# A change to a kernel

A Trainium2 kernel in raw Bass. Each change is traced through the code before it is run; then its result is given, and at the end why.

## The inputs

From the reference program:

~~~python
kernel_name = 'mk_seq_postln_d2_jaxref_r8_f47c53'
~~~

The reference program's inputs, by name, type and shape:

~~~text
L0_attn_x: float32 [8, 1024, 128]
L0_attn_proj_local: float32 [128, 128]
L0_attn_proj_global: float32 [128, 128]
L0_attn_Wl_in: float32 [384, 128]
L0_attn_bl_in: float32 [384]
L0_attn_Wl_out: float32 [128, 128]
L0_attn_bl_out: float32 [128]
L0_attn_Wg_in: float32 [384, 128]
L0_attn_bg_in: float32 [384]
L0_attn_Wg_out: float32 [128, 128]
L0_attn_bg_out: float32 [128]
L0_attn_fusion_w: float32 [2]
L0_attn_ln_gamma: float32 [128]
L0_attn_ln_beta: float32 [128]
L0_ffn_W_r: float32 [128, 128]
L0_ffn_W_k: float32 [128, 128]
L0_ffn_W_v: float32 [128, 128]
L0_ffn_mu_r: float32 [128]
L0_ffn_mu_k: float32 [128]
L1_attn_Wq: float32 [128, 128]
L1_attn_bq: float32 [128]
L1_attn_Wk: float32 [128, 128]
L1_attn_bk: float32 [128]
L1_attn_Wv: float32 [128, 128]
L1_attn_bv: float32 [128]
L1_attn_Wo: float32 [128, 128]
L1_attn_bo: float32 [128]
L1_ffn_w1_w: float32 [512, 128]
L1_ffn_w1_s: float32 [512]
L1_ffn_w2_w: float32 [512, 128]
L1_ffn_w2_s: float32 [512]
L1_ffn_h1_w: float32 [512, 512]
L1_ffn_h1_s: float32 [512]
L1_ffn_h2_w: float32 [512, 512]
L1_ffn_h2_s: float32 [512]
L1_ffn_w3_w: float32 [128, 512]
L1_ffn_w3_s: float32 [128]
~~~

## The kernel

This version passes the check below. Parts that the changes do not touch are left out, as marked.

~~~python
from contextlib import ExitStack
import numpy as np
import concourse.bass as bass
from concourse import mybir
F32 = mybir.dt.float32
BF16 = mybir.dt.bfloat16
F16 = mybir.dt.float16
I32 = mybir.dt.int32
F32R = mybir.dt.float32r
ALU = mybir.AluOpType
ACT = mybir.ActivationFunctionType
AX = mybir.AxisListType
P = 128
BATCH, SEQ = 8, 1024
TILES = BATCH * SEQ // P
UNITS = 2 * TILES
PER_BATCH = SEQ // P
HEADS, HD = 16, 8
RING = 4
J = 4
G = HEADS // J
HIDDEN = 512
HC = HIDDEN // P
GT = 4
GROUPS = TILES // GT
NE = HD + 1
EPS = 1e-5
EPS_LINEAR = 1e-6
VP = 3
NV = VP * HD + 1
SHIFT = 4.875
SPLIT = [(0, 6), (6, 11), (11, 16)]
# ... lines 33 to 36 left out
PIECE = W4_END // BATCH
C_ID, C_UT, C_LT, C_ONE, C_TRI = 0, P, 2 * P, 3 * P, 4 * P
C_MQ = C_TRI + P
C_MK = C_MQ + J
C_MM = C_MK + G
C_END = C_MM + HEADS
# ... lines 43 to 56 left out
def wait(eng, sem, value):
    if not isinstance(value, int) or value > 0:
        eng.wait_ge(sem, value)
class Chain:
    def __init__(self, eng, sem):
        self.eng, self.sem, self.base, self.k, self.past = eng, sem, 0, 0, 0
    def __call__(self, ins):
        self.k += 1
        ins.then_inc(self.sem, 1)
        self.eng.wait_ge(self.sem, self.past + (self.base + self.k))
    def before(self, passed, links):
        self.base, self.k = self.base + self.k, 0
        self.past = passed * links
    def after(self, passes, links):
        assert self.k == links, (self.k, links)
        self.base, self.k, self.past = self.base + links * passes, 0, 0
def there(t, count=TILES):
    return not isinstance(t, int) or 0 <= t < count
def windows(eng, steps, chain=None, links=0):
    for w in (-1, 0, 1):
        steps(w, w % 2)
    with eng.Fori(1, TILES // 2 - 1) as n:
        if chain:
            chain.before(n - 1, links)
        steps(2 * n, 0)
        steps(2 * n + 1, 1)
    if chain:
        chain.after(TILES // 2 - 2, links)
    for w in range(TILES - 2, TILES + 2):
        steps(w, w % 2)
def tile_of(X, t):
    return X[:, bass.ds(t, 1), :].rearrange("p a n -> p (a n)")
def build(nc, a, out):
    with ExitStack() as ctx:
        def sb(name, shape, dt=F32):
            return ctx.enter_context(nc.sbuf_tensor(name, shape, dt))
        def sem(name):
            return ctx.enter_context(nc.semaphore(name))
        psum = [ctx.enter_context(nc.psum_tensor(f"bank{i}", [P, 512], F32)) for i in range(8)]
        X = sb("X", [P, TILES, P])
# ... lines 97 to 107 left out
        def load(name, shape, src):
            t = sb(name, shape)
            loads.append((t[:], src))
            return t
# ... lines 112 to 122 left out
        wrT = load("wrT", [P, P], a["wrT"])
        wkT = load("wkT", [P, P], a["wkT"])
        wvT = load("wvT", [P, P], a["wvT"])
        mu = load("mu", [P, 2], a["mu"])
        wqkvT = sb("wqkvT", [P, 3, P])
        bqkvo = sb("bqkvo", [P, 4, P])
# ... lines 129 to 136 left out
        lower_r = sb("lower_r", [P, P], F32R)
        w4h = sb("w4h", [P, W4_END], F32R)
        w4l = sb("w4l", [P, W4_END], F32R)
        low_any = sb("low_any", [P, BATCH])
        low_sum = sb("low_sum", [P, 1])
        low_count = sb("low_count", [1, 1])
# ... lines 143 to 145 left out
        setup_pe, setup_act, setup_dve = sem("setup_pe"), sem("setup_act"), sem("setup_dve")
        w4_in, w4_high, w4_ready = sem("w4_in"), sem("w4_high"), sem("w4_ready")
        low_counted, low_known = sem("low_counted"), sem("low_known")
        dve_own, pool_own, act_own = sem("dve_own"), sem("pool_own"), sem("act_own")
# ... lines 150 to 168 left out
        def st(name, shape, dt=F32):
            return own_stage.enter_context(nc.sbuf_tensor(name, shape, dt))
# ... lines 171 to 182 left out
        pr = [[probs[:, i, g, :].rearrange("p (j q) -> p j q", j=J) for g in range(G)] for i in range(2)]
        prh = st("prh", [P, 2, G, J * P], F16)
        prl = st("prl", [P, 2, G, J * P], F16)
        osum = [st(f"osum{i}", [P, HEADS, HD]) for i in range(2)]
        rec = [st(f"rec{i}", [P, HEADS]) for i in range(2)]
        on = [st(f"on{i}", [P, P]) for i in range(2)]
        onT = [st(f"onT{i}", [P, P]) for i in range(2)]
        fused = st("fused", [P, P])
        mv = st("mv", [P, GT, 2])
        mv2 = st("mv2", [P, GT, 2])
        rs2 = st("rs2", [P, GT])
        z1 = st("z1", [P, P])
        xT_in = sem("xT_in")
        qkv_done, qkv_read = sem("qkv_done"), sem("qkv_read")
        q_ready, k_ready, bf_ready = sem("q_ready"), sem("k_ready"), sem("bf_ready")
        v_ready, m_reduced, lo_ready = sem("v_ready"), sem("m_reduced"), [sem("lo_pool"), sem("lo_dve")]
        high_ready = sem("high_ready")
        mq_done, max_ready = sem("mq_done"), sem("max_ready")
        mT_done, mxT_ready = sem("mT_done"), sem("mxT_ready")
        s_done, probs_ready = sem("s_done"), sem("probs_ready")
        o_done, o_read, on_ready = sem("o_done"), sem("o_read"), sem("on_ready")
        oT_done, onT_ready = sem("oT_done"), sem("onT_ready")
        y_done, y_stats, y_read = sem("y_done"), sem("y_stats"), sem("y_read")
        z_ready, z_stats, x1_ready = sem("z_ready"), sem("z_stats"), sem("x1_ready")
        PJ, M, S, OB, TR, Y = psum[0], psum[1:3], psum[3:5], psum[5], psum[6], psum[7]
        own_stage.close()
        xs = [st(f"xs{h}", [P, 1 + GT * P]) for h in range(2)]
        xmix = [st(f"xmix{i}", [P, GT * P]) for i in range(2)]
        tmp = [st(f"tmp{i}", [P, GT * P]) for i in range(2)]
        ka = st("ka", [P, GT * P])
        th = st("th", [P, GT * P])
        w4 = st("w4", [P, W4_END])
        w4_loads = [(w4[:, W4_DOWN:W4_END].rearrange("p (c n) -> p c n", n=P), a["w3T"].rearrange("(c p) n -> p c n", p=P))]
        for n, at, rows in (("w1T", W4_UP, P), ("w2T", W4_UP + HIDDEN, P), ("h1T", W4_H1, HIDDEN), ("h2T", W4_H2, HIDDEN)):
            cols = slice(at, at + rows // P * HIDDEN)
            w4_loads.append((w4[:, cols].rearrange("p (c n) -> p c n", n=HIDDEN), a[n].rearrange("(c p) n -> p c n", p=P)))
        f_xg, f_tr, f_xs, f_mix, f_k, f_ka, f_r, f_th, f_v, f_z, f_stats, x2_ready = map(sem, (
            "f_xg", "f_tr", "f_xs", "f_mix", "f_k", "f_ka", "f_r", "f_th", "f_v", "f_z", "f_stats", "x2_ready"))
        own_stage.close()
        xg3 = [st(f"xg3{i}", [P, P]) for i in range(2)]
        xT3 = st("xT3", [P, P])
        relu3 = [st(f"relu3{i}", [P, 2, P]) for i in range(2)]
        ex3 = [st(f"ex3{i}", [P, 2, P]) for i in range(2)]
        va3 = [st(f"va3{i}", [P, HEADS, NE]) for i in range(2)]
        phi = [st(f"phi{i}", [P, 2, P]) for i in range(4)]
        kv = [st(f"kv{i}", [P, HEADS, NE, HD]) for i in range(2)]
        kvh = [st(f"kvh{i}", [P, HEADS, NE, HD], F32R) for i in range(2)]
        kvl = [st(f"kvl{i}", [P, HEADS, NE, HD], F32R) for i in range(2)]
        prod = st("prod", [P, HEADS, NE, HD])
        num = st("num", [P, HEADS, NE])
        rec3 = st("rec3", [P, HEADS])
        den3 = st("den3", [P, HEADS])
        o3 = st("o3", [P, P])
        oT3 = st("oT3", [P, P])
        z3 = [st(f"z3{i}", [P, P]) for i in range(2)]
# ... lines 238 to 256 left out
        def _(sp):
# ... lines 258 to 265 left out
            with sp.Fori(1, TILES) as w:
                sp.wait_ge(qkv_done, 2 * w)
                sp.dma_start(xTw[:], xT_win[:, bass.ds(w, 1), :].rearrange("p a n -> p (a n)")).then_inc(xT_in, 16)
            sp.wait_ge(x1_ready, TILES)
            for dst, src in w4_loads:
                sp.dma_start(dst, src).then_inc(w4_in, 16)
            with sp.Fori(0, GROUPS) as g:
                sp.wait_ge(x4_ready, g + 1)
                sp.dma_start(out_tok[:, bass.ds(g * GT, GT), :], X[:, bass.ds(g * GT, GT), :]).then_inc(stored, 16)
            sp.wait_ge(stored, 16 * GROUPS)
        @block.tensor
        def _(pe):
            pe.wait_ge(first_in, 16 * len(first_loads))
            for b in range(2):
                pe.matmul(psum[b][:, 0:3 * P], projT[b][:], winT[b][:], start=True, stop=True).then_inc(setup_pe, 1)
            pe.wait_ge(consts_ready, 1)
            def project(u, b):
                if b == 0:
                    pe.wait_ge(xT_in, 8 * u + 16)
                wait(pe, qkv_read, u)
                pe.matmul(PJ[:, 0:P], wcT[b][:, 0:P], xTw[:], start=True, stop=True)
                pe.matmul(PJ[:, P:2 * P], wcT[b][:, P:2 * P], xTw[:], start=True, stop=True)
                pe.matmul(PJ[:, 2 * P:3 * P], xTw[:], wcT[b][:, 2 * P:3 * P], start=True, stop=True).then_inc(qkv_done, 1)
            def max_scores(u, r, j):
                if j == 0:
                    pe.wait_ge(bf_ready, 2 * u + 2)
                wait(pe, m_reduced, J * u + j - 1)
                pe.matmul(M[j % 2][:], qxb[r][:, j, :], kzb[r][:].rearrange("p g k -> p (g k)"),
                          start=True, stop=True).then_inc(mq_done, 1)
            def turn_max(u, b):
                pe.wait_ge(max_ready, u + 1)
                wait(pe, onT_ready, u - 2)
                pe.transpose(TR[:].bitcast(BF16)[:, 0:P], mx[b][:], ident_b[:]).then_inc(mT_done, 1)
            def scores(u, b, r, g):
                if g == 0:
                    if isinstance(u, int) and u == 0:
                        pe.wait_ge(consts_ready, 2)
                    pe.wait_ge(mxT_ready, u + 1)
                wait(pe, high_ready, G * u + g - 1)
                s = S[g % 2][:]
                pe.matmul(s, kz[r][:, g, :], qx[r][:].rearrange("p j q -> p (j q)"), start=True, stop=False)
                for j in range(J):
                    pe.matmul(s[:, j * P:(j + 1) * P], pick_b[:, J * g + j, :], mxT[b][:], start=False, stop=False)
                pe.matmul(s, ident_b[:], tri_b[:].rearrange("p j q -> p (j q)"), start=False, stop=True).then_inc(s_done, 1)
            def values(u, b, g):
                if g == 0:
# ... lines 312 to 315 left out
                for j in range(J):
                    h = G * g + j
                    cols = slice(j * P, (j + 1) * P)
                    pe.matmul(OB[:, h * NV:(h + 1) * NV], prh[:, b, g, cols], vs[b][:, h, :], start=True, stop=False)
                    mm = pe.matmul(OB[:, h * NV:(h + 1) * NV], prl[:, b, g, cols], vs[b][:, h, :], start=False, stop=True)
                if g == G - 1:
                    mm.then_inc(o_done, 1)
            def turn_out(u, b):
                pe.wait_ge(on_ready, u + 1)
                pe.wait_ge(mxT_ready, u + 3 if there(u + 2, UNITS) else UNITS)
                wait(pe, onT_ready, u)
                pe.transpose(TR[:, 0:P], on[b][:], ident).then_inc(oT_done, 1)
            def out_project(w):
                pe.wait_ge(onT_ready, 2 * w + 2)
                wait(pe, y_read, w)
                pe.matmul(Y[:, 0:P], onT[0][:], wos[0][:], start=True, stop=False)
                pe.matmul(Y[:, 0:P], onT[1][:], wos[1][:], start=False, stop=True).then_inc(y_done, 1)
            def steps(w, i):
                for b in range(2):
# ... lines 335 to 348 left out
                        max_scores(u + 1, (r + 1) % RING, 2)
                    if before:
                        values(u - 1, 1 - b, 2)
                    if next_one:
                        max_scores(u + 1, (r + 1) % RING, 3)
                    if there(u + 2, UNITS):
                        project(u + 2, b)
                    if before:
                        values(u - 1, 1 - b, 3)
                    if here:
                        scores(u, b, r, 2)
                    if next_one:
                        turn_max(u + 1, 1 - b)
                    if here:
                        scores(u, b, r, 3)
                        values(u, b, 0)
                        values(u, b, 1)
            windows(pe, steps)
            K2, R2, V2, T2 = psum[0:4]
            pe.wait_ge(weights_in, 16 * len(loads))
            pe.wait_ge(x1_ready, TILES)
            def turn_x2(g):
                pe.wait_ge(f_xg, g + 1)
                wait(pe, f_xs, g)
                for t in range(GT):
                    mm = pe.transpose(T2[:, t * P:(t + 1) * P], xg[:, t * P:(t + 1) * P], ident)
                mm.then_inc(f_tr, 1)
            def shift_ffn(g, ahead=True):
                pe.wait_ge(f_mix, g + 1)
                wait(pe, f_ka, g)
                pe.matmul(K2[:], wkT[:], xmix[1][:], start=True, stop=True).then_inc(f_k, 1)
                wait(pe, f_th, g)
                for t in range(GT):
                    mm = pe.matmul(R2[:, t * P:(t + 1) * P], xmix[0][:, t * P:(t + 1) * P], wrT[:], start=True, stop=True)
                mm.then_inc(f_r, 1)
                if ahead:
                    turn_x2(g + 2)
                pe.wait_ge(f_ka, g + 1)
                wait(pe, f_z, g)
                for t in range(GT):
                    mm = pe.matmul(V2[:, t * P:(t + 1) * P], ka[:, t * P:(t + 1) * P], wvT[:], start=True, stop=True)
                mm.then_inc(f_v, 1)
            turn_x2(0)
            turn_x2(1)
            with pe.Fori(0, BATCH - 1) as n:
                shift_ffn(2 * n)
                shift_ffn(2 * n + 1)
            shift_ffn(GROUPS - 2, ahead=False)
            shift_ffn(GROUPS - 1, ahead=False)
            pe.wait_ge(w4_ready, BATCH + 1)
            pe.matmul(psum[7][:, 0:1], ones, low_sum[:], start=True, stop=True).then_inc(low_counted, 1)
            XT, QKV, SUMS, OT, Y3 = psum[0], psum[1], psum[2:5], psum[5], psum[6]
            pe.wait_ge(x2_ready, GROUPS)
            def turn_x3(t, k):
                pe.wait_ge(l_xg, t + 1)
                wait(pe, l_xT, t)
                pe.transpose(XT[:, 0:P], xg3[k % 2][:], ident).then_inc(l_tr, 1)
            def project3(t):
                pe.wait_ge(l_xT, t + 1)
                wait(pe, l_qread, t)
                pe.matmul(QKV[:, 0:3 * P], ones_b[:], b3[:, 0:3, :].rearrange("p c n -> p (c n)"), start=True, stop=False)
                pe.matmul(QKV[:, 0:3 * P], xT3[:], wqkvT[:].rearrange("p c n -> p (c n)"),
                          start=False, stop=True).then_inc(l_qkv, 1)
            def sums(k, part, matrix, start):
                lo, hi = SPLIT[part]
                for kvx in (kvh, kvl):
                    mm = pe.matmul(SUMS[part][:, 0:(hi - lo) * NE * HD], matrix[:],
                                   kvx[k % 2][:, lo:hi].rearrange("p h e d -> p (h e d)"),
                                   start=start and kvx is kvh, stop=True, skip_group_check=True)
                return mm
            def upto(t, k, part):
                if part != 1:
                    pe.wait_ge((l_kvl, None, l_kvl2)[part], t + 1)
                wait(pe, l_read, 3 * (t - 1) + part + 1)
                sums(k, part, upper_r, start=k == 0).then_inc(l_cum, 1)
            def behind(t, k, part):
                pe.wait_ge(l_read, 3 * t + part + 1)
                sums(k, part, lower_r, start=False)
            def turn_o3(t):
                pe.wait_ge(l_o, t + 1)
                wait(pe, l_oTs, t)
                pe.transpose(OT[:, 0:P], o3[:], ident).then_inc(l_oT, 1)
            def out_project3(t):
                pe.wait_ge(l_oTs, t + 1)
                wait(pe, l_yread, t)
                pe.matmul(Y3[:, 0:P], ones_b[:], b3[:, 3, :], start=True, stop=False)
                pe.matmul(Y3[:, 0:P], oT3[:], woT[:], start=False, stop=True).then_inc(l_y, 1)
            def batch3(n):
                for k in range(PER_BATCH):
# ... lines 438 to 463 left out
            pe.wait_ge(low_known, 1)
            def products(bank, pairs, parts, turned=False, ready=None):
                for c, (w, x) in enumerate(pairs):
                    if ready:
                        pe.wait_ge(ready[0], ready[1] + (c + 1))
                    for n, (i, j) in enumerate(parts):
                        ab = (x[j], w[i]) if turned else (w[i], x[j])
                        mm = pe.matmul(bank, *ab, start=c == 0 and n == 0, stop=c == len(pairs) - 1 and n == len(parts) - 1)
                return mm
            def turn_x4(g):
                pe.wait_ge(g_xg, g + 1)
                wait(pe, g_xT, g)
                for t in range(GT):
                    mm = pe.transpose(T4[:, t * P:(t + 1) * P], xg[:, t * P:(t + 1) * P], ident)
                mm.then_inc(g_tr, 1)
            def up(g, o, parts):
                if o == 0:
                    pe.wait_ge(g_xT, g + 1)
                wait(pe, g_gate, HC * g + o - 1)
                for at, bank, done in ((W4_UP, U4, g_u), (W4_UP + HIDDEN, V4, g_v)):
                    cols = slice(at + o * P, at + (o + 1) * P)
                    products(bank[o % 2][:], [((w4h[:, cols], w4l[:, cols]), (xTh[:], xTl[:]))], parts).then_inc(done, 1)
            def hidden(g, o, parts, at, high, low, ready, done, read, read_before):
                if o >= 2:
                    pe.wait_ge(read, HC * g + o - 1)
                else:
                    wait(pe, read_before, HC * (g - (done is g_l1)) + o + 3)
                pairs = []
                for c in range(HC):
                    cols = slice(at + c * HIDDEN + o * P, at + c * HIDDEN + (o + 1) * P)
                    pairs.append(((w4h[:, cols], w4l[:, cols]), (high[:, c, :], low[:, c, :])))
                products(L4[o % 2][:], pairs, parts, ready=(ready, HC * g) if o == 0 else None).then_inc(done, 1)
            def down(g, parts):
                pe.wait_ge(g_hc, HC * g + HC)
                wait(pe, g_yread, g)
                for t in range(GT):
                    ts, pairs = slice(t * P, (t + 1) * P), []
                    for c in range(HC):
                        cols = slice(W4_DOWN + c * P, W4_DOWN + (c + 1) * P)
                        pairs.append(((w4h[:, cols], w4l[:, cols]), (hch[:, c, ts], hcl[:, c, ts])))
                    mm = products(Y4[:, ts], pairs, parts, turned=True)
                mm.then_inc(g_y, 1)
            def steps(g, parts):
                ahead = there(g + 1, GROUPS)
# ... lines 508 to 519 left out
            def groups(parts):
                turn_x4(0)
                for o in range(HC):
                    up(0, o, parts)
                turn_x4(1)
                steps(0, parts)
                with pe.Fori(1, GROUPS - 2) as g:
                    steps(g, parts)
                steps(GROUPS - 2, parts)
                steps(GROUPS - 1, parts)
                down(GROUPS - 1, parts)
# ... lines 531 to 535 left out
        def _(act):
# ... lines 537 to 540 left out
            def exp_scores(u, b, g):
                act.wait_ge(s_done, G * u + g + 1)
                act.activation(probs[:, b, g, :], S[g % 2][:], ACT.Exp).then_inc(probs_ready, 1)
                act.activation(prh[:, b, g, :], S[g % 2][:], ACT.Exp).then_inc(high_ready, 1)
            def read_out(u, b):
                act.wait_ge(oT_done, u + 1)
                act.activation(onT[b][:], TR[:, 0:P], ACT.Copy).then_inc(onT_ready, 1)
            def round_qk(u, r):
                act.wait_ge(q_ready, u + 1)
                act.activation(qxb[r][:], qx[r][:], ACT.Copy).then_inc(bf_ready, 1)
                act.wait_ge(k_ready, u + 1)
                act.activation(kzb[r][:], kz[r][:], ACT.Copy).then_inc(bf_ready, 1)
# ... lines 553 to 570 left out
            def stage_x(g, turned, ready):
                wait(act, turned, g)
                act.activation(xg[:].rearrange("p (t n) -> p t n", t=GT), X[:, bass.ds(GT * g, GT), :], ACT.Copy).then_inc(ready, 1)
            def read_xT2(g, h):
                act.wait_ge(f_tr, g + 1)
                wait(act, f_mix, g - 1)
                if h:
                    act.activation(xs[1][:, 0:1], xs[0][:, GT * P:GT * P + 1], ACT.Copy)
                act.activation(xs[h][:, 1:1 + GT * P], T2[:], ACT.Copy).then_inc(f_xs, 1)
            def group2(g, h):
                act.wait_ge(f_k, g + 1)
                wait(act, f_v, g)
                own(act.activation(ka[:], K2[:], ACT.Relu))
                act.activation(ka[:], ka[:], ACT.Square).then_inc(f_ka, 1)
                if there(g + 2, GROUPS):
                    read_xT2(g + 2, h)
                if there(g + 3, GROUPS):
                    stage_x(g + 3, f_tr, f_xg)
                act.wait_ge(f_r, g + 1)
                wait(act, f_z, g)
                act.activation(th[:], R2[:], ACT.Tanh, scale=0.5).then_inc(f_th, 1)
            def split_w4(c):
                cols = bass.ds(c * PIECE, PIECE)
                act.activation(w4h[:, cols], w4[:, cols], ACT.Copy).then_inc(w4_high, 1)
            stage_x(0, f_tr, f_xg)
            read_xT2(0, 0)
# ... lines 597 to 614 left out
            XT, QKV, OT = psum[0], psum[1], psum[5]
            act.wait_ge(x2_ready, GROUPS)
            act.wait_ge(low_known, 1)
            def stage_x3(t, k):
                wait(act, l_tr, t - 1)
                act.activation(xg3[k % 2][:], tile_of(X, t), ACT.Copy).then_inc(l_xg, 1)
            def read_x3(t):
                act.wait_ge(l_tr, t + 1)
                wait(act, l_qkv, t)
                act.activation(xT3[:], XT[:, 0:P], ACT.Copy).then_inc(l_xT, 1)
            def features(t, k):
                act.wait_ge(l_qkv, t + 1)
                wait(act, l_phi, t - 1)
                wait(act, l_kv, t - 1)
                qk = QKV[:, 0:2 * P].rearrange("p (c n) -> p c n", c=2)
                act.activation(relu3[k % 2][:], qk, ACT.Relu)
                act.activation(ex3[k % 2][:], qk, ACT.Exp)
                act.activation(va3[k % 2][:, :, 0:HD], QKV[:, 2 * P:3 * P].rearrange("p (h d) -> p h d", d=HD),
                               ACT.Copy).then_inc(l_qread, 1)
            def round_kv(t, k):
                act.wait_ge(l_kv, t + 1)
                wait(act, l_cum, 3 * (t - 1) + 1)
                act.activation(kvh[k % 2][:], kv[k % 2][:], ACT.Copy).then_inc(l_kvh, 1)
            def read_o3(t):
                act.wait_ge(l_oT, t + 1)
                wait(act, l_y, t)
                act.activation(oT3[:], OT[:, 0:P], ACT.Copy).then_inc(l_oTs, 1)
# ... lines 642 to 672 left out
            def read_x4(g):
                act.wait_ge(g_tr, g + 1)
                act.activation(xTh[:], T4[:], ACT.Copy).then_inc(g_xTh, 1)
            def gate_tanh(g, o):
                act.wait_ge(g_u, HC * g + o + 1)
                wait(act, g_gate, HC * g + o - 1)
                act.activation(th4[o % 2][:], U4[o % 2][:], ACT.Tanh, scale=halfs[:, 0, o:o + 1]).then_inc(g_th, 1)
            def round_gated(g, o):
                act.wait_ge(g_gate, HC * g + o + 1)
                act.activation(hah[:, o, :], gated[o % 2][:], ACT.Copy).then_inc(g_hah, 1)
            def gelu(g, o, high, i, done, split, ready):
                act.wait_ge(done, HC * g + o + 1)
                wait(act, split, HC * g + o - 1)
                if o < 2:
                    wait(act, split_other(split), HC * (g - (split is g_hb)) + o + 3)
                scale = scol[:, i, o:o + 1]
                act.activation(hid[o % 2][:], L4[o % 2][:], ACT.Gelu, scale=scale)
                act.activation(high[:, o, :], L4[o % 2][:], ACT.Gelu, scale=scale).then_inc(ready, 1)
            def split_other(split):
                return g_hc if split is g_hb else g_hb
# ... lines 693 to 730 left out
        def _(dve):
# ... lines 732 to 740 left out
            link(dve.tensor_reduce(fsm[:, 0:1], fw[:], AX.X, ALU.max))
            dve.tensor_scalar(fsm[:, 2:4], fw[:], fsm[:, 0:1], None, ALU.subtract).then_inc(setup_dve, 1)
            dve.tensor_copy(ident_b[:], ident)
            dve.tensor_copy(tri_b[:], cst[:, C_TRI:C_TRI + P].unsqueeze(1).to_broadcast([P, J, P]))
# ... lines 745 to 758 left out
            def over(mask, n):
                return cst[:, mask:mask + n].unsqueeze(2).to_broadcast([P, n, P])
            def copies(bank, n):
                return bank.unsqueeze(1).to_broadcast([P, n, P])
            def read_qkv(u, b, r):
                dve.wait_ge(qkv_done, u + 1)
                wait(dve, v_ready, u - 1)
                dve.scalar_tensor_tensor(out=qx[r][:], in0=copies(PJ[:, 0:P], J), scalar=bq[b][:, 0:1],
                                         in1=over(C_MQ, J), op0=ALU.add, op1=ALU.mult).then_inc(q_ready, 1)
                dve.scalar_tensor_tensor(out=kz[r][:], in0=copies(PJ[:, P:2 * P], G), scalar=bq[b][:, 1:2],
                                         in1=over(C_MK, G), op0=ALU.add, op1=ALU.mult).then_inc(k_ready, 1)
                dve.tensor_tensor(v32[b][:], PJ[:, 2 * P:3 * P].rearrange("p (h d) -> p h d", d=HD),
                                  bv[b][:].rearrange("p (h d) -> p h d", d=HD), ALU.add).then_inc(qkv_read, 1)
            def reduce_max(u, b, j):
                dve.wait_ge(mq_done, J * u + j + 1)
                dve.tensor_reduce(m32[b][:, j, :], M[j % 2][:].rearrange("p (g k) -> p g k", g=G),
                                  AX.X, ALU.max, negate=True).then_inc(m_reduced, 1)
            def split_max(u, b):
                dve.wait_ge(m_reduced, J * u + J)
                m = m32[b][:].rearrange("p j g -> p g j")
                parts = mx[b][:].rearrange("p (g r) -> p g r", g=G)
                link(dve.tensor_copy(parts[:, :, 0:J], m))
                dve.tensor_tensor(parts[:, :, HD:HD + J], m, parts[:, :, 0:J], ALU.subtract).then_inc(max_ready, 1)
            def low_part(u, b, g):
                dve.wait_ge(high_ready, G * u + g + 1)
                dve.tensor_tensor(prl[:, b, g, :], probs[:, b, g, :], prh[:, b, g, :], ALU.subtract).then_inc(lo_ready[1], 1)
            def read_max(u, b):
                dve.wait_ge(mT_done, u + 1)
                dve.tensor_copy(mxT[b][:], TR[:].bitcast(BF16)[:, 0:P]).then_inc(mxT_ready, 1)
            def normalise(u, b):
                dve.wait_ge(o_done, u + 1)
                o = OB[:, 0:HEADS * NV].rearrange("p (h e) -> p h e", e=NV)
                dve.reciprocal(rec[b][:].unsqueeze(2), o[:, :, NV - 1:NV])
                dve.tensor_reduce(osum[b][:], o[:, :, 0:VP * HD].rearrange("p h (c d) -> p h d c", c=VP),
                                  AX.X, ALU.add).then_inc(o_read, 1)
                dve.wait_ge(o_read, u + 1)
                dve.tensor_tensor(on[b][:].rearrange("p (h d) -> p h d", d=HD), osum[b][:],
                                  rec[b][:].unsqueeze(2).to_broadcast([P, HEADS, HD]), ALU.mult).then_inc(on_ready, 1)
            def fuse(w):
                dve.wait_ge(y_done, w + 1)
                wait(dve, z_ready, w)
                dve.tensor_tensor(fused[:], Y[:, 0:P], fbias[:], ALU.add).then_inc(y_read, 1)
                dve.wait_ge(y_read, w + 1)
                dve.bn_stats(st6[:, 0, :], fused[:])
                dve.drain()
                dve.bn_aggr(mv[:, 0, :], st6[:, 0, :]).then_inc(y_stats, 1)
            def residual_stats(w):
                dve.wait_ge(z_ready, w + 1)
                dve.bn_stats(st6[:, 1, :], z1[:])
                dve.drain()
                dve.bn_aggr(mv2[:, 0, :], st6[:, 1, :]).then_inc(z_stats, 1)
# ... lines 810 to 819 left out
                        residual_stats(w - 2)
                    if next_one:
                        reduce_max(u + 1, 1 - b, 2)
                        reduce_max(u + 1, 1 - b, 3)
                        split_max(u + 1, 1 - b)
                    if before:
                        normalise(u - 1, 1 - b)
                    if next_one:
                        read_max(u + 1, 1 - b)
                    if there(u + 2, UNITS):
                        read_qkv(u + 2, b, (r + 2) % RING)
                    if b == 1 and there(w - 1):
                        fuse(w - 1)
                    if here:
                        low_part(u, b, 2)
            LINKS = 4
            windows(dve, steps, link, LINKS)
            V2 = psum[2]
            def statistics(z, m, count, done):
                for t in range(count):
                    dve.bn_stats(st6[:, t, :], z[:, t, :])
                dve.drain()
                for t in range(count):
                    last = dve.bn_aggr(m[:, t, :], st6[:, t, :])
                last.then_inc(done, 1)
            def mix(g, h):
                dve.wait_ge(f_xs, g + 1)
                wait(dve, f_r, g)
                for i in range(2):
                    last = dve.tensor_scalar(tmp[i][:], xs[h][:, 0:GT * P], omu[:, i:i + 1], None, ALU.mult)
                link(last)
                for i in range(2):
                    last = dve.scalar_tensor_tensor(out=xmix[i][:], in0=xs[h][:, 1:1 + GT * P], scalar=mu[:, i:i + 1],
                                                    in1=tmp[i][:], op0=ALU.mult, op1=ALU.add)
                last.then_inc(f_mix, 1)
            def group2(g, h, ahead=True):
                if ahead:
                    mix(g + 1, 1 - h)
                dve.wait_ge(f_v, g + 1)
                dve.wait_ge(f_th, g + 1)
                wait(dve, x2_ready, g - 1)
                z = zt[h][:]
                dve.scalar_tensor_tensor(out=z.rearrange("p t n -> p (t n)"), in0=th[:], scalar=1.0, in1=V2[:],
                                         op0=ALU.add, op1=ALU.mult).then_inc(f_z, 1)
                dve.wait_ge(f_z, g + 1)
                link(dve.scalar_tensor_tensor(out=z, in0=z, scalar=0.5, in1=X[:, bass.ds(GT * g, GT), :],
                                              op0=ALU.mult, op1=ALU.add))
                statistics(z, mvp[h], GT, f_stats)
            def low_w4(c):
                cols = bass.ds(c * PIECE, PIECE)
                dve.wait_ge(w4_high, c + 1)
                link(dve.tensor_tensor(w4l[:, cols], w4[:, cols], w4h[:, cols].bitcast(F32), ALU.subtract))
                link(dve.tensor_scalar(w4[:, cols], w4l[:, cols].bitcast(F32), 0.0, None, ALU.not_equal))
                dve.tensor_reduce(low_any[:, bass.ds(c, 1)], w4[:, cols], AX.X, ALU.max).then_inc(w4_ready, 1)
            dve.wait_ge(x1_ready, TILES)
            dve.memset(xs[0][:, 0:1], 0.0)
            dve.wait_ge(weights_in, 16 * len(loads))
            link(dve.tensor_scalar(omu[:], mu[:], -1.0, 1.0, ALU.mult, ALU.add))
            dve.tensor_scalar(halfs[:, 0, :], scol[:, 0, :], 0.5, None, ALU.mult)
            link(dve.tensor_tensor(halfs[:, 1, :], scol[:, 0, :], scol[:, 1, :], ALU.mult))
            link(dve.tensor_scalar(halfs[:, 1, :], halfs[:, 1, :], 0.5, None, ALU.mult))
            mix(0, 0)
            group2(0, 0)
            group2(1, 1)
            LINKS = 6
            with dve.Fori(1, BATCH - 1) as n:
                link.before(n - 1, LINKS)
                group2(2 * n, 0)
                low_w4(n - 1)
                group2(2 * n + 1, 1)
            link.after(BATCH - 2, LINKS)
            group2(GROUPS - 2, 0)
            low_w4(BATCH - 2)
            low_w4(BATCH - 1)
            group2(GROUPS - 1, 1, ahead=False)
            dve.wait_ge(w4_ready, BATCH)
            dve.tensor_reduce(low_sum[:], low_any[:], AX.X, ALU.max).then_inc(w4_ready, 1)
            dve.wait_ge(low_counted, 1)
            dve.tensor_copy(low_count[:], psum[7][0:1, 0:1]).then_inc(low_known, 1)
            SUMS, Y3 = psum[2:5], psum[6]
            def elu(t, k):
                dve.wait_ge(l_qread, t + 1)
                dve.scalar_tensor_tensor(out=phi[k % 4][:], in0=ex3[k % 2][:], scalar=1.0, in1=relu3[k % 2][:],
                                         op0=ALU.min, op1=ALU.add).then_inc(l_phi, 1)
            def low_kv(t, k):
                dve.wait_ge(l_kvh, t + 1)
                hs = slice(0, SPLIT[1][1])
                dve.tensor_tensor(kvl[k % 2][:, hs], kv[k % 2][:, hs], kvh[k % 2][:, hs].bitcast(F32), ALU.subtract).then_inc(l_kvl, 1)
            def attend(t, k, part):
                lo, hi = SPLIT[part]
                n = hi - lo
                dve.wait_ge(l_cum, 3 * t + part + 1)
                if part == 0:
                    dve.wait_ge(l_phi, t + 1)
                q = phi[k % 4][:, 0, lo * HD:hi * HD].rearrange("p (h d) -> p h d", d=HD)
                dve.tensor_tensor(prod[:, lo:hi], SUMS[part][:, 0:n * NE * HD].rearrange("p (h e d) -> p h e d", e=NE, d=HD),
                                  q.unsqueeze(2).to_broadcast([P, n, NE, HD]), ALU.mult).then_inc(l_read, 1)
            def finish(t, k):
                quotient, residual, i = there(t), there(t - 1), (k - 1) % 2
                if quotient:
                    dve.wait_ge(l_read, 3 * t + 3)
                    dve.tensor_reduce(num[:], prod[:], AX.X, ALU.add).then_inc(l_num, 1)
                if residual:
                    dve.wait_ge(l_y, t)
                    wait(dve, x3_ready, t - 2)
                    dve.tensor_tensor(z3[i][:], Y3[:, 0:P], tile_of(X, t - 1), ALU.add).then_inc(l_yread, 1)
                if quotient:
                    dve.wait_ge(l_num, t + 1)
                    dve.tensor_scalar(den3[:].unsqueeze(2), num[:, :, HD:NE], EPS_LINEAR, None, ALU.add).then_inc(l_den, 1)
                if residual:
                    dve.wait_ge(l_yread, t)
# ... lines 931 to 942 left out
            def batch3(n):
                for k in range(PER_BATCH):
                    t = PER_BATCH * n + k
                    attend(t, k, 0)
                    attend(t, k, 1)
                    attend(t, k, 2)
                    if there(t + 2):
                        elu(t + 2, k + 2)
                    if there(t + 1):
                        low_kv(t + 1, k + 1)
                    finish(t, k)
# ... lines 954 to 966 left out
            def low_x(g):
                dve.wait_ge(g_xTh, g + 1)
                dve.tensor_tensor(xTl[:], T4[:], xTh[:].bitcast(F32), ALU.subtract).then_inc(g_xT, 1)
            def gate(g, o):
                i = o % 2
                dve.wait_ge(g_th, HC * g + o + 1)
                link(dve.scalar_tensor_tensor(out=t4[i][:], in0=th4[i][:], scalar=1.0, in1=U4[i][:],
                                              op0=ALU.add, op1=ALU.mult))
                dve.wait_ge(g_v, HC * g + o + 1)
                wait(dve, g_ha, HC * g + o - 1)
                dve.scalar_tensor_tensor(out=gated[i][:], in0=t4[i][:], scalar=halfs[:, 1, o:o + 1], in1=V4[i][:],
                                         op0=ALU.mult, op1=ALU.mult).then_inc(g_gate, 1)
            def low_hidden(g, o, high, low, done, ready):
                dve.wait_ge(done, HC * g + o + 1)
                dve.tensor_tensor(low[:, o, :], hid[o % 2][:], high[:, o, :].bitcast(F32), ALU.subtract).then_inc(ready, 1)
            def residual4(g):
                dve.wait_ge(g_y, g + 1)
                dve.tensor_tensor(y4[:], Y4[:].rearrange("p (t n) -> p t n", t=GT),
                                  s3[:].unsqueeze(1).to_broadcast([P, GT, P]), ALU.mult).then_inc(g_yread, 1)
                wait(dve, x4_ready, g)
                dve.wait_ge(g_yread, g + 1)
                dve.tensor_tensor(zt[0][:], y4[:], X[:, bass.ds(GT * g, GT), :], ALU.add).then_inc(g_z, 1)
                dve.wait_ge(g_z, g + 1)
                statistics(zt[0][:], mvp[0], GT, g_stats)
# ... lines 991 to 1010 left out
            LINKS = HC
# ... lines 1012 to 1019 left out
        def _(pool):
            link = Chain(pool, pool_own)
            pool.wait_ge(consts_ready, 2)
            def inverse_std(r, m, count):
                link(pool.tensor_tensor(r[:, 0:count].unsqueeze(2), m[:, 0:count, 1:2], eps[:, 0:count].unsqueeze(2), ALU.add))
                link(pool.tensor_tensor(r[:, 0:count], r[:, 0:count], half[:, 0:count], ALU.pow))
            def spread(col):
                return col.unsqueeze(2).to_broadcast([P, col.shape[1], P])
            def inner_norm(w):
                if isinstance(w, int) and w == 0:
                    pool.wait_ge(x_in, 16 * BATCH)
                pool.wait_ge(y_stats, w + 1)
                inverse_std(rs, mv, 1)
                link(pool.tensor_tensor(z1[:], fused[:], mv[:, 0, 0:1].to_broadcast([P, P]), ALU.subtract))
                link(pool.tensor_tensor(z1[:], z1[:], rs[:, 0:1].to_broadcast([P, P]), ALU.mult))
                link(pool.tensor_tensor(z1[:], z1[:], gamma[:], ALU.mult))
                pool.tensor_tensor(z1[:], z1[:], beta[:], ALU.add)
                pool.drain()
                pool.tensor_tensor(z1[:], z1[:], tile_of(X, w), ALU.add).then_inc(z_ready, 1)
            def outer_norm(w):
                pool.wait_ge(z_stats, w + 1)
                inverse_std(rs2, mv2, 1)
                pool.tensor_tensor(z1[:], z1[:], mv2[:, 0, 0:1].to_broadcast([P, P]), ALU.subtract)
                pool.drain()
                pool.tensor_tensor(tile_of(X, w), z1[:], rs2[:, 0:1].to_broadcast([P, P]), ALU.mult).then_inc(x1_ready, 1)
            def split_values(u, b):
                pool.wait_ge(qkv_read, u + 1)
                one = ones.rearrange("p (h d) -> p h d", d=HD)
                v, part = v32[b][:], [vs[b][:, :, c * HD:(c + 1) * HD] for c in range(VP)]
                wait(pool, o_done, u - 1)
                link(pool.tensor_tensor(part[0], v, one, ALU.mult))
                link(pool.tensor_tensor(vr[:], v, part[0], ALU.subtract))
                link(pool.tensor_tensor(part[1], vr[:], one, ALU.mult))
                pool.tensor_tensor(part[2], vr[:], part[1], ALU.subtract).then_inc(v_ready, 1)
                pool.wait_ge(v_ready, u + 1)
            def low_part(u, b, g):
                pool.wait_ge(high_ready, G * u + g + 1)
                pool.tensor_tensor(prl[:, b, g, :], probs[:, b, g, :], prh[:, b, g, :], ALU.subtract).then_inc(lo_ready[0], 1)
            def steps(w, i):
                for b in range(2):
                    u, r = 2 * w + b, 2 * i + b
                    if there(u, UNITS):
                        low_part(u, b, 0)
                        low_part(u, b, 1)
                    if there(u + 1, UNITS):
                        split_values(u + 1, 1 - b)
                    if there(w - 2):
                        (inner_norm, outer_norm)[b](w - 2)
            LINKS = 2 * (7 + 2 * 3)
            windows(pool, steps, link, LINKS)
            def norm(stats, ready, n, z, m, first_tile, count):
                pool.wait_ge(stats, n + 1)
                inverse_std(rs, m, count)
                pool.tensor_tensor(z, z, spread(m[:, 0:count, 0]), ALU.subtract)
                pool.drain()
                pool.tensor_tensor(X[:, bass.ds(first_tile, count), :], z, spread(rs[:, 0:count]), ALU.mult).then_inc(ready, 1)
                pool.wait_ge(ready, n + 1)
            pool.wait_ge(weights_in, 16 * len(loads))
            def copy(dst, src, row=None):
                one = ones if len(src.shape) == 2 else ones.unsqueeze(1).to_broadcast([P, src.shape[1], P])
                rows = slice(0, P) if row is None else slice(row, row + 1)
                return pool.tensor_tensor(dst[rows], src[rows], one[rows], ALU.mult)
# ... lines 1082 to 1096 left out
            def products(t, k):
                pool.wait_ge(l_phi, t + 1)
                wait(pool, l_kvl, t - 1)
                wait(pool, l_kvl2, t - 1)
                pool.tensor_tensor(kv[k % 2][:], va3[k % 2][:].unsqueeze(3).to_broadcast([P, HEADS, NE, HD]),
                                   phi[k % 4][:, 1, :].rearrange("p (h d) -> p h d", d=HD).unsqueeze(2)
                                   .to_broadcast([P, HEADS, NE, HD]), ALU.mult).then_inc(l_kv, 1)
            def low_kv(t, k):
                pool.wait_ge(l_kvh, t + 1)
                hs = slice(SPLIT[2][0], HEADS)
                pool.tensor_tensor(kvl[k % 2][:, hs], kv[k % 2][:, hs], kvh[k % 2][:, hs].bitcast(F32), ALU.subtract).then_inc(l_kvl2, 1)
            def batch3(n):
                for k in range(PER_BATCH):
                    t = PER_BATCH * n + k
                    if there(t + 1):
                        low_kv(t + 1, k + 1)
                    if there(t + 2):
                        products(t + 2, k + 2)
                    if there(t - 1):
                        i = (k - 1) % 2
                        norm(l_stats, x3_ready, t - 1, z3[i][:].unsqueeze(1), mvp[i], t - 1, 1)
# ... lines 1118 to 1121 left out
            LINKS = 2 * PER_BATCH
# ... lines 1123 to 1128 left out
            def low_gated(g):
                for o in range(HC):
                    pool.wait_ge(g_hah, HC * g + o + 1)
                    pool.tensor_tensor(hal[:, o, :], gated[o % 2][:], hah[:, o, :].bitcast(F32), ALU.subtract).then_inc(g_ha, 1)
            def steps(g):
                if there(g + 1, GROUPS):
                    low_gated(g + 1)
                if there(g - 1, GROUPS):
                    norm(g_stats, x4_ready, g - 1, zt[0][:], mvp[0], GT * (g - 1), GT)
            low_gated(0)
            steps(0)
            LINKS = 2
# ... lines 1141 to 1146 left out
def kernel(**inputs):
# ... lines 1148 to 1173 left out
    dram = {n: nc.dram_tensor(f"in_{n}", t.shape, mybir.dt.from_np(t.dtype), kind="ExternalInput").ap()
            for n, t in arrays.items()}
    out = nc.dram_tensor("out_y", [BATCH * SEQ, P], F32, kind="ExternalOutput").ap()
# ... lines 1177 to 1180 left out
~~~

## The check

Each version is built for the chip and then run in the instruction-level simulator with its race detector on. The run must end, and the outputs must be finite and agree with the reference within bounds. A version can fail by a data race, a semaphore race, a deadlock, NaN or inf, wrong values, a read of memory that it has not written, or a refusal by the build. The simulator fills memory that was never written with NaN and refuses most reads of bytes that still belong to an earlier tile.

## Change 1, to the kernel above

~~~diff
--- before.py
+++ after.py
@@ -207,7 +207,7 @@
         PJ, M, S, OB, TR, Y = psum[0], psum[1:3], psum[3:5], psum[5], psum[6], psum[7]
         own_stage.close()
         xs = [st(f"xs{h}", [P, 1 + GT * P]) for h in range(2)]
-        xmix = [st(f"xmix{i}", [P, GT * P]) for i in range(2)]
+        xmix = [[st(f"xmix{h}{i}", [P, GT * P]) for i in range(2)] for h in range(2)]
         tmp = [st(f"tmp{i}", [P, GT * P]) for i in range(2)]
         ka = st("ka", [P, GT * P])
         th = st("th", [P, GT * P])
@@ -373,13 +373,13 @@
                 for t in range(GT):
                     mm = pe.transpose(T2[:, t * P:(t + 1) * P], xg[:, t * P:(t + 1) * P], ident)
                 mm.then_inc(f_tr, 1)
-            def shift_ffn(g, ahead=True):
+            def shift_ffn(g, h, ahead=True):
                 pe.wait_ge(f_mix, g + 1)
                 wait(pe, f_ka, g)
-                pe.matmul(K2[:], wkT[:], xmix[1][:], start=True, stop=True).then_inc(f_k, 1)
+                pe.matmul(K2[:], wkT[:], xmix[h][1][:], start=True, stop=True).then_inc(f_k, 1)
                 wait(pe, f_th, g)
                 for t in range(GT):
-                    mm = pe.matmul(R2[:, t * P:(t + 1) * P], xmix[0][:, t * P:(t + 1) * P], wrT[:], start=True, stop=True)
+                    mm = pe.matmul(R2[:, t * P:(t + 1) * P], xmix[h][0][:, t * P:(t + 1) * P], wrT[:], start=True, stop=True)
                 mm.then_inc(f_r, 1)
                 if ahead:
                     turn_x2(g + 2)
@@ -391,10 +391,10 @@
             turn_x2(0)
             turn_x2(1)
             with pe.Fori(0, BATCH - 1) as n:
-                shift_ffn(2 * n)
-                shift_ffn(2 * n + 1)
-            shift_ffn(GROUPS - 2, ahead=False)
-            shift_ffn(GROUPS - 1, ahead=False)
+                shift_ffn(2 * n, 0)
+                shift_ffn(2 * n + 1, 1)
+            shift_ffn(GROUPS - 2, 0, ahead=False)
+            shift_ffn(GROUPS - 1, 1, ahead=False)
             pe.wait_ge(w4_ready, BATCH + 1)
             pe.matmul(psum[7][:, 0:1], ones, low_sum[:], start=True, stop=True).then_inc(low_counted, 1)
             XT, QKV, SUMS, OT, Y3 = psum[0], psum[1], psum[2:5], psum[5], psum[6]
@@ -844,17 +844,26 @@
                 last.then_inc(done, 1)
             def mix(g, h):
                 dve.wait_ge(f_xs, g + 1)
-                wait(dve, f_r, g)
+                wait(dve, f_r, g - 1)
+                wait(dve, f_mix, g)
                 for i in range(2):
                     last = dve.tensor_scalar(tmp[i][:], xs[h][:, 0:GT * P], omu[:, i:i + 1], None, ALU.mult)
                 link(last)
                 for i in range(2):
-                    last = dve.scalar_tensor_tensor(out=xmix[i][:], in0=xs[h][:, 1:1 + GT * P], scalar=mu[:, i:i + 1],
+                    last = dve.scalar_tensor_tensor(out=xmix[h][i][:], in0=xs[h][:, 1:1 + GT * P], scalar=mu[:, i:i + 1],
                                                     in1=tmp[i][:], op0=ALU.mult, op1=ALU.add)
                 last.then_inc(f_mix, 1)
-            def group2(g, h, ahead=True):
+            def low_w4(c):
+                cols = bass.ds(c * PIECE, PIECE)
+                dve.wait_ge(w4_high, c + 1)
+                link(dve.tensor_tensor(w4l[:, cols], w4[:, cols], w4h[:, cols].bitcast(F32), ALU.subtract))
+                link(dve.tensor_scalar(w4[:, cols], w4l[:, cols].bitcast(F32), 0.0, None, ALU.not_equal))
+                dve.tensor_reduce(low_any[:, bass.ds(c, 1)], w4[:, cols], AX.X, ALU.max).then_inc(w4_ready, 1)
+            def group2(g, h, ahead=True, pieces=()):
                 if ahead:
                     mix(g + 1, 1 - h)
+                for c in pieces:
+                    low_w4(c)
                 dve.wait_ge(f_v, g + 1)
                 dve.wait_ge(f_th, g + 1)
                 wait(dve, x2_ready, g - 1)
@@ -865,12 +874,6 @@
                 link(dve.scalar_tensor_tensor(out=z, in0=z, scalar=0.5, in1=X[:, bass.ds(GT * g, GT), :],
                                               op0=ALU.mult, op1=ALU.add))
                 statistics(z, mvp[h], GT, f_stats)
-            def low_w4(c):
-                cols = bass.ds(c * PIECE, PIECE)
-                dve.wait_ge(w4_high, c + 1)
-                link(dve.tensor_tensor(w4l[:, cols], w4[:, cols], w4h[:, cols].bitcast(F32), ALU.subtract))
-                link(dve.tensor_scalar(w4[:, cols], w4l[:, cols].bitcast(F32), 0.0, None, ALU.not_equal))
-                dve.tensor_reduce(low_any[:, bass.ds(c, 1)], w4[:, cols], AX.X, ALU.max).then_inc(w4_ready, 1)
             dve.wait_ge(x1_ready, TILES)
             dve.memset(xs[0][:, 0:1], 0.0)
             dve.wait_ge(weights_in, 16 * len(loads))
@@ -885,13 +888,10 @@
             with dve.Fori(1, BATCH - 1) as n:
                 link.before(n - 1, LINKS)
                 group2(2 * n, 0)
-                low_w4(n - 1)
-                group2(2 * n + 1, 1)
+                group2(2 * n + 1, 1, pieces=[n - 1])
             link.after(BATCH - 2, LINKS)
             group2(GROUPS - 2, 0)
-            low_w4(BATCH - 2)
-            low_w4(BATCH - 1)
-            group2(GROUPS - 1, 1, ahead=False)
+            group2(GROUPS - 1, 1, ahead=False, pieces=[BATCH - 2, BATCH - 1])
             dve.wait_ge(w4_ready, BATCH)
             dve.tensor_reduce(low_sum[:], low_any[:], AX.X, ALU.max).then_inc(w4_ready, 1)
             dve.wait_ge(low_counted, 1)
~~~

### Trace

1. Hunks in order.
 - Stage 2 allocation: `xmix` becomes a 2 by 2 nest, four [P, 512] F32 tensors in place of two.
 - PE `shift_ffn` gains `h`; the K2 and R2 matmuls read `xmix[h][1]` and `xmix[h][0]`.
 - PE calls pass 0 for even g and 1 for odd g.
 - DVE `mix`: the `f_r` wait drops from g to g - 1, `wait(dve, f_mix, g)` is added, and the output becomes `xmix[h][i]`.
 - `low_w4` is defined earlier, and `group2` takes `pieces` and runs them after `mix(g + 1, 1 - h)`.
 - The old definition is removed.
 - The DVE loop and tail move `low_w4` inside the odd `group2`.

2. Space. Two more tensors of 512*4 = 2048 bytes add 4096 per partition.
 - The `w4_loads` columns are 512 (down), 1024 (up), 2048 (h1) and 2048 (h2), so 5632 columns, 22528 bytes, if W4_END ends there.
 - Stage 2 is now xs 4104 + xmix 8192 + tmp 4096 + ka 2048 + th 2048 + w4 22528 = 43016.
 - Stage 3 is xg3 1024, xT3 512, relu3 2048, ex3 2048, va3 1152, phi 4096, kv/kvh/kvl 27648, prod 4608, num 576, rec3 and den3 128, o3 and oT3 1024, z3 1024: 45888.
 - Both open after `own_stage.close()`, and stage 3 is still the larger, so the peak does not rise.

3. Do indices agree between the engines? DVE calls `mix(0, 0)`, and `group2(g, h)` calls `mix(g + 1, 1 - h)`: mix(1,1), mix(2,0), and in the loop n=3 mix(7,1), mix(8,0). The last is `group2(GROUPS - 2, 0)` giving mix(15,1). PE uses `shift_ffn(2 * n, 0)` and `shift_ffn(2 * n + 1, 1)`, then (14,0) and (15,1). Slot h equals g mod 2 on both sides. PE waits `f_mix` at g + 1 before reading, so each tensor is written under that name before its first read.

4. Can mix(g) overwrite a slot still being read? Slot h was last read by group g - 2.
 - `mm.then_inc(f_r, 1)` sits on that group's last R2 matmul, the (g - 1)th increment.
 - mix(2) waits `f_r` >= 1, after R2(0); mix(8) waits 7, after R2(6); mix(15) waits 14, after R2(13).
 - The K2 read of the same slot is an earlier matmul on PE. The Trainium skill states that matmuls start and complete in program order, so `f_r` covers it.
 - For g = 0 and 1 the value is not positive and the slot has no reader. The weaker wait suffices for xmix.

5. What else did the old `f_r` >= g order? The `tmp` pair is single. Old `f_r` at g implied PE had passed `f_mix` >= g, hence that the previous mix had finished reading `tmp`. At g - 1 that implication is lost. The new `wait(dve, f_mix, g)` replaces it: mix(5) waits 5, which is completion of the second `scalar_tensor_tensor` of mix(4). Both earlier readers are in DVE's strict FIFO ahead of that increment. Only DVE increments `f_mix`, and g mixes precede mix(g), so the wait can always be met and no other increment can meet it. `link(last)` still separates the new tmp writes from their reads.

6. Does an earlier mix meet the ACT writer of `xs`? `mix` waits `f_xs` >= g + 1 for its data. The overwrite, `read_xT2(g + 2, h)`, waits `f_mix` >= g + 1, after mix(g). The column write `xs[1][:, 0:1]` comes after the same wait. Neither condition relied on `f_r`. Closed.

7. PE with a mix running ahead. When mix(g+1) ends before R2(g), `f_mix` may already stand at g + 2, which satisfies a >= wait with the right slot. K2(g+1) still waits `f_ka` at g + 1 and R2(g+1) waits `f_th` at g + 1, so the banks psum[0] and psum[1] stay guarded against the ACT reads. V2 waits `f_z`, and T2 waits `f_xs`. No bank guard changed.

8. Moved `low_w4`: can its wait on `w4_high` deadlock? The ACT lines placing `split_w4` are partly left out, so dependence is compared.
 - Old: DVE waited `w4_high` >= n after z(2n). Reaching there required `f_th` >= 2n + 1, issued at the end of ACT group2(2n).
 - New: it also passes mix(2n + 2) first. That needs `f_xs` >= 2n + 3, produced by read_xT2(2n + 2), which ACT issues in group2(2n) before that tanh; and `f_r` >= 2n + 1, which ACT had to see before the tanh.
 - So mix(2n + 2) needs nothing beyond what z(2n) already forced, and it releases more work before the piece.
 - At n = 1: z(2) done, mix(4), piece 0, then z(3). The tail runs pieces 6 and 7 before z(15), as before, since `ahead=False` omits the mix there.

9. Piece coverage: loop n = 1..6 gives pieces 0..5, and the tail gives 6 and 7. Eight `w4_ready` increments meet `dve.wait_ge(w4_ready, BATCH)`, and the `low_sum` reduction makes nine, matching PE's `BATCH + 1`.

10. Chain count. A loop trip links mix 1 + z 1, mix 1, low_w4 2, z 1 = 6, which equals `LINKS = 6`; `link.after(BATCH - 2, LINKS)` is consistent. Each link waits at once, so reordering the links leaves the running count right. Inside `low_w4`, w4l and w4 are written then read across a link each. Its last instruction, `tensor_reduce` into a `low_any` column, is read only after the `w4_ready` wait; the next instruction writes `zt[h]` and touches no byte of it.

11. Do shifted stage addresses expose reuse? Stage 2 starts behind `x1_ready` >= TILES on SP, DVE and PE. ACT's first write to xs follows `f_tr`, which follows PE's wait. Stage 3 in ACT waits `x2_ready` >= GROUPS and `low_known`. `x2_ready` at 16 follows z(15), hence every xmix read through `f_v`, and `low_known` follows all w4 work. Any stage 3 constant fill (va3's ones column) is in lines left out; under a sequential layout va3 at 5632 to 6784 lies in xmix both before and after the change.

12. Legality: xmix operands keep their shape, dtype and partition start; DVE reads xs and tmp and writes SBUF, and PE reads SBUF. `low_w4` is defined before `group2` runs it.

13. Weighing: the riskiest new access is mix(g) rewriting `tmp` and `xmix[h]` while PE still works on group g - 1. `wait(dve, f_mix, g)` closes tmp, and `wait(dve, f_r, g - 1)` with alternating slots closes xmix. No fault was found, so a pass is the forecast, with small doubt from left-out ACT and stage 3 lines.

Verdict before the run: it passes the check (chance of passing: 94 in 100).

### Result

The version passed the check.

## Why change 1 passed

A near version failed with a data race:

~~~text
RaceCondition: Single-core race (core 0)
WRITE(tmp0) without proper synchronization with prior op READ(tmp0) which is DVE instruction #2270, but this WRITE is only synchronized with DVE instructions through #2269.
Prior Instruction I-5685 : DVE TensorScalarPtr wait:S[dve_own]>=137 out=[dt.float32@xmix00_set:[[512, 128], [1, 512]]] in=[dt.float32@xs0_set+1:[[513, 128], [1, 512]], dt.float32@mu_set:[[2, 128], [1, 1]], dt.float32@tmp0_set:[[512, 128], [1, 512]]] op0=AluOpType.mult reverse0=False op1=AluOpType.add reverse1=False apply_transpose=False is_tensor_scalar_addr=False is_scalar_tensor_tensor=True is_tensor_tensor_scan=False negate_second_output=False 
[cut]
~~~

From that version to this one:

~~~diff
--- before.py
+++ after.py
@@ -846,4 +846,5 @@
                 dve.wait_ge(f_xs, g + 1)
                 wait(dve, f_r, g - 1)
+                wait(dve, f_mix, g)
                 for i in range(2):
                     last = dve.tensor_scalar(tmp[i][:], xs[h][:, 0:GT * P], omu[:, i:i + 1], None, ALU.mult)
~~~

The weakest place was the single `tmp` pair. `xmix` became two slots per half, but `tmp[0]` and `tmp[1]` are still rewritten by every `mix`. Before the change, `wait(dve, f_r, g)` covered them indirectly: PE increments `f_r` for group g - 1 only after `pe.wait_ge(f_mix, g + 1)` for that group, so the previous mix had finished reading `tmp`. With `wait(dve, f_r, g - 1)` that implication reaches only the mix two groups back.

`wait(dve, f_mix, g)` restores it: the last `scalar_tensor_tensor` of mix(g - 1) carries the increment, and the reader of `tmp[0]` stands before it on the same engine.

The near version differs only by that line. Its message names a WRITE(tmp0) against the prior READ(tmp0), I-5685, whose `out` is `xmix00_set` and whose input is `tmp0_set`: the first `scalar_tensor_tensor` of an even mix. The write is ordered "only ... through #2269", one instruction short of #2270.

The deciding rule, shown by the message, is that a later DVE write needs a proven wait on an earlier DVE read of the same bytes, or an explicit drain between them. The `xmix` slots themselves are kept by `f_r` at g - 1, since PE matmuls complete in program order.

On a chip. No chip run of this version is shown, and a pass in the simulator leaves that open.

The trace in hindsight. The forecast was right. Step 5 decided it: it asked what else `f_r` at g had ordered, found `tmp`, and closed it with `wait(dve, f_mix, g)`; the near run confirms that need. Step 4 closed the `xmix` slots. Step 10 has one slip that does not change its conclusion: after piece 6 the next DVE compute instruction is the `tensor_tensor` of `low_w4(BATCH - 1)`, which writes other columns of `w4l`, and not the write of `zt[h]`. Steps 2, 8 and 11 rested partly on left-out lines: the value of W4_END, the placing of `split_w4`, and the stage 3 constant fills. The pass settles those doubts for the simulator.

To carry over. When one buffer is doubled and its wait relaxed by a group, list every other buffer that the old wait ordered indirectly, single scratch tiles on the same engine included, and find a wait that still covers each.
